# A change to a kernel

A Trainium2 kernel in raw Bass. Each change is traced through the code before it is run; then its result is given, and at the end why.

## The inputs

From the reference program:

~~~python
kernel_name = 'mk_adaln_d1_jaxref_r4_bb4f68'
~~~

The reference program's inputs, by name, type and shape:

~~~text
L0_attn_x: float32 [8, 2048, 256]
L0_attn_Wq: float32 [256, 1024]
L0_attn_Wk: float32 [256, 1024]
L0_attn_Wv: float32 [256, 1024]
L0_attn_Wo: float32 [1024, 256]
L0_attn_Wa: float32 [256, 16]
L0_attn_ba: float32 [16]
L0_ffn_gate_W: float32 [256, 8]
L0_ffn_gate_b: float32 [8]
L0_ffn_expert_W: float32 [8, 256, 256]
L0_ffn_expert_b: float32 [8, 256]
L0_c: float32 [8, 256]
L0_wmod: float32 [256, 1536]
~~~

## The kernel

This version passes the check below. Parts that the changes do not touch are left out, as marked.

~~~python
import concourse.bass as bass
from concourse import mybir
from contextlib import ExitStack
F32 = mybir.dt.float32
F32R = mybir.dt.float32r
ALU = mybir.AluOpType
ACT = mybir.ActivationFunctionType
AX_X = mybir.AxisListType.X
BATCH, SEQ, D = 8, 2048, 256
HEADS, DH = 16, 64
P_DIM = HEADS * DH
EXPERTS = 8
# ... lines 13 to 19 left out
CH = 128
CK = 64
SLICE = CH // 4
NCH = 4
GT = CH * NCH
NCK = GT // CK
NG = BATCH * SEQ // GT
GPB = SEQ // GT
KT = D // 128
PAIRS = HEADS // 2
PT = P_DIM // 128
VW = DH + 1
LO = 32
ROWS_B = 64
def after(eng, sem, count):
    if isinstance(count, int) and count <= 0:
        return
    eng.wait_ge(sem, count)
def exists(T):
    return not isinstance(T, int) or 0 <= T < NG
def leads(T):
    return isinstance(T, int) and T == -1
# ... lines 42 to 49 stand in the diff
    return (job, T + ahead, s if ahead == 0 else 1 - s, k) if exists(T + ahead) else (None, T, s, k)
def batch_row(T):
    b = T // GPB if isinstance(T, int) else T >> (GPB.bit_length() - 1)
    return b if isinstance(b, int) else b.with_bounds(min_val=0, max_val=BATCH - 1)
def attention_steps(eng, step):
    for T in (-1, 0, 1):
        for u in range(PAIRS):
# ... lines 57 to 61 left out
    for T in (NG - 2, NG - 1):
# ... lines 63 to 68 left out
    for T in range(GPB):
# ... lines 70 to 73 left out
    for T in range(NG - GPB, NG):
        group(T, T % GPB)
def adaln_block(nc, x, Wq, Wk, Wv, Wo, Wa, ba, gate_W, gate_b, expert_W, expert_b, c, wmod, out):
    tokens = x.rearrange("b (g c p) d -> (b g) p c d", p=CH, c=NCH)
    out_tokens = out.rearrange("b (g c p) d -> (b g) p c d", p=CH, c=NCH)
    x1_dram = nc.dram_tensor("x1_dram", [NG, CH, NCH, D], F32, kind="Internal").ap()
    rows_dram = nc.dram_tensor("rows_dram", [2, 2, PAIRS, 2, GT], F32, kind="Internal").ap()
    gates_dram = nc.dram_tensor("gates_dram", [2, BATCH, D], F32, kind="Internal").ap()
    with ExitStack() as keep:
        mod = keep.enter_context(nc.sbuf_tensor("mod", [128, 4, KT, BATCH], F32))
        ident = keep.enter_context(nc.sbuf_tensor("ident", [128, 128], F32))
# ... lines 85 to 91 stand in the diff
    with ExitStack() as ctx:
        def sb(name, shape, dt=F32):
            return ctx.enter_context(nc.sbuf_tensor(name, shape, dt))
        def sem(name):
            return ctx.enter_context(nc.semaphore(name))
# ... lines 97 to 103 left out
        ga = sb("ga", [128, BATCH, D])
        eye8 = sb("eye8", [128, NCK, CK])
        first = sb("chunk_first", [128, 1])
        later = sb("chunk_later", [128, 1])
        bound = sb("bound", [128, NG // 2])
        neg_bound = sb("neg_bound", [128, NG // 2])
        half_neg = sb("half_neg", [128, NCH])
        silu_t = sb("silu_t", [128, KT, BATCH])
# ... lines 112 to 117 stand in the diff
        rstd = sb("rstd", [128, NCH])
        h32 = sb("h32", [128, KT, GT])
        h_hi = [sb(f"h_hi{i}", [128, KT, GT + CK], F32R) for i in range(2)]
        h_lo = [sb(f"h_lo{i}", [128, KT, GT + CK], F32R) for i in range(2)]
        v_sb = sb("v_sb", [128, NCH, HEADS, VW])
# ... lines 123 to 125 left out
        a_row = sb("a_row", [HEADS, GT])
        lam_row = sb("lam_row", [HEADS, GT])
        a_bc = [sb(f"a_bc{i}", [128, GT]) for i in range(2)]
        lam_bc = [sb(f"lam_bc{i}", [128, GT]) for i in range(2)]
# ... lines 130 to 137 stand in the diff
        kd_sb = sb("kd_sb", [128, NCH, 128])
        s_mid = sb("s_mid", [128, 2, NCK - 1, VW])
        carry = sb("carry", [128, 2, PAIRS, VW])
        den = sb("den", [128, 2, NCH])
        rden = sb("rden", [128, 2, NCH])
        o_sb = sb("o_sb", [128, NCH, 128])
# ... lines 144 to 155 stand in the diff
        silu_e = sem("silu_e"); silu_step = sem("silu_step"); silu_ps = sem("silu_ps"); siluT_ready = sem("siluT_ready")
        mod_ps = sem("mod_ps"); mod_ready = sem("mod_ready"); gates_step = sem("gates_step")
        gates_stored = sem("gates_stored"); ga_loaded = sem("ga_loaded"); ba_ready = sem("ba_ready")
        x_loaded = sem("x_loaded"); res_loaded = sem("res_loaded"); x1_stored = sem("x1_stored")
        ln_step = sem("ln_step"); var_ready = sem("var_ready"); rstd_ready = sem("rstd_ready"); xn_ready = sem("xn_ready")
        hT_ps = sem("hT_ps"); h32_ready = sem("h32_ready"); h_hi_ready = sem("h_hi_ready"); h_lo_ready = sem("h_lo_ready")
        z_ps = sem("z_ps"); zb_ready = sem("zb_ready"); z_exp = sem("z_exp"); a_step = sem("a_step"); a_ready = sem("a_ready")
        arow_ps = sem("arow_ps"); a_row_ready = sem("a_row_ready"); lam_row_ready = sem("lam_row_ready")
        rows_stored = sem("rows_stored"); rows_seen = sem("rows_seen"); a_loaded = [sem(f"a_loaded{i}") for i in range(2)]; lam_loaded = [sem(f"lam_loaded{i}") for i in range(2)]
        v_ps = sem("v_ps"); v_ready = sem("v_ready")
        wo_ps = sem("wo_ps"); wo_scaled = sem("wo_scaled"); x1_ready = sem("x1_ready")
        stats_seen = sem("stats_seen"); norm_seen = sem("norm_seen"); inputs_seen = sem("inputs_seen")
        q_ps = sem("q_ps"); q_exp = sem("q_exp"); q_neg = sem("q_neg"); q_ready = sem("q_ready")
        k_ps = sem("k_ps"); k_exp = sem("k_exp"); k_neg = sem("k_neg"); k_ready = sem("k_ready")
# ... lines 170 to 183 stand in the diff
        def kept(t, raw):
            return [(wide(t[:, i * (t.shape[1] // len(raw)):(i + 1) * (t.shape[1] // len(raw)), :], "k n"), r) for i, r in enumerate(raw)]
        big_w = [(w_hi["wq"], w_lo["wq"], [v_flat[:, 0:W]]), (w_hi["wv"], w_lo["wv"], [v_flat[:, W:2 * W]]),
                 (w_hi["wk"], w_lo["wk"], [p_flat, qk_flat]),
                 (wo_hi[:, 0:PT // 2, :], wo_lo[:, 0:PT // 2, :], [res_flat]),
                 (wo_hi[:, PT // 2:, :], wo_lo[:, PT // 2:, :], [qs_flat])]
        LOADS = [1, 8, 2, 1, 1]
        SPLIT_AT = {0: (WQ,), 1: (WV,), 3: (WK,), 4: (WO0, WO1)}
# ... lines 192 to 195 left out
        def place(hd, ch):
            m = (ch - hd) % NCK
            return m % 2, m // 2
        def v_col(p, hd):
            return p // 4 * 8 + hd * 4 + p % 4
        block = ctx.enter_context(nc.Block())
        @block.sync
        def _(sp):
# ... lines 204 to 208 left out
            for half in range(2):
                for kt in range(KT):
                    sp.dma_start(wmod_part[half][kt], wm[:, kt, half * 3 * D:(half + 1) * 3 * D]).then_inc(wmod_loaded, 16)
            def load_weight(n, src):
                raws = big_w[n][2]
                rows = src.shape[0] // len(raws)
                for i, raw in enumerate(raws):
                    sp.dma_start(raw.rearrange("p (k n) -> p k n", n=src.shape[1]),
                                 src[i * rows:(i + 1) * rows].rearrange("(k p) n -> p k n", p=128)).then_inc(w_loaded[n], 16)
            load_weight(WQ, Wq)
            wv_heads = Wv.rearrange("(k p) (b q h d) -> k b h p q d", p=128, b=2, q=PAIRS // 2, h=2)
            for kt in range(KT):
                for half in range(2):
                    for hd in range(2):
                        at = kt * P_DIM + (half * 2 + hd) * (P_DIM // 4)
                        sp.dma_start(big_w[WV][2][0][:, at:at + P_DIM // 4].rearrange("p (q d) -> p q d", d=DH),
                                     wv_heads[kt, half, hd]).then_inc(w_loaded[WV], 16)
# ... lines 226 to 233 left out
            def store_rows(T, sT):
# ... lines 235 to 243 left out
                for hd in range(2):
                    sp.dma_start(rows_dram[sT, 1, :, hd, :], lam_row[hd * PAIRS:(hd + 1) * PAIRS, :]).then_inc(rows_stored, 16)
                sp.wait_ge(rows_stored, (T + 1) * 16 * ROW_STORES)
                sp.sem_inc(rows_seen)
            def step(T, s, u):
                Tb, pb, b = unit(T, u, 2)
                Tn, pn, n4 = unit(T, u, 4)
                sn = s if u + 4 < PAIRS else 1 - s
                if u == 1 and exists(T - 1):
                    after(sp, x1_ready, T * 2)
                    sp.dma_start(x1_dram[bass.ds(T - 1, 1)].rearrange("g p c d -> (g p) c d"), x_res[:, :, :])\
                      .then_inc(x1_stored, 16)
                if u == 1 and exists(T):
                    if isinstance(T, int) and T == 0:
                        sp.wait_ge(lo_split, WO0 + 1)
# ... lines 259 to 265 stand in the diff
                if u == 4 and exists(T + 1):
                    store_rows(T + 1, 1 - s)
                if exists(Tn):
                    slot = pn % 2
                    if exists(Tb):
                        sp.wait_ge(decay_ready, b + 1)
                    for half in range(2):
                        sp.dma_start(a_bc[slot][half * CK:(half + 1) * CK, :], rows_dram[sn, 0, pn, half].partition_broadcast(CK))\
                          .then_inc(a_loaded[slot], 16)
                    if exists(Tb):
                        sp.wait_ge(state_step, (b + 1) * NCK)
# ... lines 277 to 281 left out
            sp.wait_ge(x1_ready, 2 * NG)
            sp.dma_start(x1_dram[NG - 1], x_res[:, :, :]).then_inc(x1_stored, 16)
            sp.wait_ge(x1_stored, 16 * NG)
        @block.gpsimd
        def _(pool):
# ... lines 287 to 301 stand in the diff
            pool.memset(neg_bound[:, :], 0.0).then_inc(fills, 1)
            pool.memset(first[:, :], 0.0).then_inc(fills, 1)
            pool.memset(later[:, :], 1.0).then_inc(fills, 1)
            pool.memset(half_neg[:, :], -0.5).then_inc(consts_ready, 1)
            pool.wait_ge(fills, 6)
            pool.memset(bound[:, :].rearrange("p (r e) -> p r e", e=2)[:, :, 1:2], BIG).then_inc(consts_ready, 1)
            pool.memset(neg_bound[:, :].rearrange("p (r e) -> p r e", e=2)[:, :, 1:2], -BIG).then_inc(consts_ready, 1)
            pool.affine_select(out=ident[:, :], in_=ident[:, :], compare_op=ALU.not_equal, fill=1.0, base=0,
                               pattern=[[-1, 128]], channel_multiplier=1).then_inc(consts_ready, 1)
            for t, fill, pattern in ((eye8[:, :, :], 1.0, [[0, NCK], [-1, CK]]), (first[:, :], 1.0, [[-1, 1]]), (later[:, :], 0.0, [[-1, 1]])):
                pool.affine_select(out=t, in_=t, compare_op=ALU.not_equal, fill=fill, base=0, pattern=pattern,
                                   channel_multiplier=1).then_inc(fills, 1)
            pool.wait_ge(fills, 9)
# ... lines 315 to 322 stand in the diff
                pool.tensor_tensor(h_lo[s][:, kt, 0:GT], h32[:, kt, :], h_hi[s][:, kt, 0:GT].bitcast(F32), ALU.subtract)
                pool.tensor_tensor(h_lo[s][:, kt, GT:GT + CK], h32[:, kt, 0:CK], h_hi[s][:, kt, GT:GT + CK].bitcast(F32),
                                   ALU.subtract).then_inc(h_lo_ready, 1)
            def add_residual(T, j):
                if j == 0:
# ... lines 328 to 362 stand in the diff
            act.wait_ge(small_loaded, 16 * SMALL)
            act.activation(c_e, c_sb, ACT.Exp, scale=-1.0).then_inc(silu_e, 1)
            def split_weight(n):
                hi, _, raws = big_w[n]
                act.wait_ge(w_loaded[n], 16 * LOADS[n])
                for part, raw in kept(hi, raws):
                    ins = act.activation(part, raw, ACT.Copy)
                ins.then_inc(hi_split, 1)
            def v_out(T, half, t):
                act.wait_ge(v_ps, T * 8 + half * NCH + t + 1)
                hs = half * (HEADS // 2)
                act.activation(v_sb[:, t, hs:hs + HEADS // 2, 0:DH],
                               DENSE[:, :].rearrange("p (h d) -> p h d", d=DH), ACT.Copy).then_inc(v_ready, 1)
            def h_out(T, s):
                act.wait_ge(hT_ps, T * 2 + 2)
                act.wait_ge(mod_ready, 2)
                b = batch_row(T)
                for kt in range(KT):
                    act.activation(h32[:, kt, :], HT[kt][:, :], ACT.Identity, bias=mod[:, 0, kt, bass.ds(b, 1)],
                                   scale=mod[:, 1, kt, bass.ds(b, 1)]).then_inc(h32_ready, 1)
                for kt in range(KT):
                    act.wait_ge(h32_ready, T * 2 + kt + 1)
                    act.activation(h_hi[s][:, kt, 0:GT], h32[:, kt, :], ACT.Copy)
                    act.activation(h_hi[s][:, kt, GT:GT + CK], h32[:, kt, 0:CK], ACT.Copy).then_inc(h_hi_ready, 1)
            def dense_out(T, s, u, part):
# ... lines 388 to 392 left out
                if job == "a":
                    act.wait_ge(arow_ps, of + 1)
                    after(act, rows_stored, of * 16 * ROW_STORES)
                    act.activation(a_row[:, :], DENSE[0:HEADS, :], ACT.Copy).then_inc(a_row_ready, 1)
# ... lines 397 to 401 left out
            def step(T, s, u):
                n = T * PAIRS + u
                Ta, _, a = unit(T, u, 3)
# ... lines 405 to 409 left out
                if exists(T):
                    after(act, oT_lo_ready, n)
                    act.wait_ge(oT_ps, n + 1)
                    act.activation(oT32[:, :], K[:, :], ACT.Copy).then_inc(oT32_ready, 1)
                    act.activation(oT_hi[:, u, :], K[:, :], ACT.Copy).then_inc(oT_hi_ready, 1)
                dense_out(T, s, u, 1)
# ... lines 416 to 422 stand in the diff
                    if isinstance(Ta, int) and a == 0:
# ... lines 424 to 429 stand in the diff
                                                 KTR[:, hd, t * CK:(t + 1) * CK], ACT.Copy,
                                                 scale=decay[:, hd, t, CK - 1:CK])
                    ins.then_inc(kd_ready, 1)
            attention_steps(act, step)
        @block.tensor
        def _(pe):
            pe.wait_ge(consts_ready, 7)
            pe.wait_ge(silu_step, 3)
            for kt in range(KT):
                mm = pe.transpose(DENSE[:, kt * BATCH:(kt + 1) * BATCH], c_e[:, kt * 128:(kt + 1) * 128],
                                  ident[0:BATCH, 0:BATCH])
            mm.then_inc(silu_ps, 1)
# ... lines 442 to 450 left out
            for g in range(2):
                for k2 in range(KT):
                    mm = pe.matmul(GATES[0:BATCH, g * D:(g + 1) * D], silu_t[:, k2, :],
                                   wmod_part[g][k2][:, 2 * D:3 * D], start=(k2 == 0), stop=(k2 == KT - 1))
            mm.then_inc(mod_ps, 1)
            pe.wait_ge(mod_ready, 3)
            pe.wait_ge(gates_step, 3)
            def three_pass(dst, pairs):
                last = len(pairs) - 1
                for n, (s_hi, s_lo, m_hi, m_lo) in enumerate(pairs):
                    pe.matmul(dst, s_hi, m_hi, start=(n == 0), stop=False)
                    pe.matmul(dst, s_hi, m_lo, start=False, stop=False)
                    mm = pe.matmul(dst, s_lo, m_hi, start=False, stop=(n == last))
                return mm
            def project(Tn, sn, p, w, dst, done):
                h, l = h_hi[sn], h_lo[sn]
                cols = slice(p * 128, (p + 1) * 128)
# ... lines 468 to 475 stand in the diff
                        mm = pe.transpose(HT[kt][:, ch * CH:(ch + 1) * CH], xn[:, ch, kt * 128:(kt + 1) * 128], ident[:, :])
# ... lines 477 to 482 stand in the diff
                            mm = pe.matmul(DENSE[at:at + SLICE, ch * HEADS:(ch + 1) * HEADS],
                                           h32[:, kt, ch * CH + at:ch * CH + at + SLICE],
                                           wa[:, kt, :].rearrange("p (q h) -> p h q", h=2),
                                           start=(kt == 0), stop=(kt == KT - 1))
                mm.then_inc(z_ps, 1)
            def arow_job(T):
                pe.wait_ge(a_ready, T + 1)
                pe.wait_ge(v_ready, T * 8 + 1)
                for ch in range(NCH):
                    mm = pe.transpose(DENSE[0:ROWS_B + HEADS, ch * CH:(ch + 1) * CH], a_cols[:, ch, :], ident[:, :])
                mm.then_inc(arow_ps, 1)
            def v_job(T, s, half, t):
                n = T * 8 + half * NCH + t
                if half == 0 and t == 0:
                    pe.wait_ge(zb_ready, T + 1)
# ... lines 498 to 503 stand in the diff
                else:
                    pe.wait_ge(v_ready, n)
                if isinstance(T, int) and T == 0 and n == 0:
                    pe.wait_ge(lo_split, WV + 1)
                pe.wait_ge(h_lo_ready, T * 2 + 2)
                for hd in range(2):
                    tok = slice(t * CH + hd * CK, (t + 1) * CH + hd * CK)
                    cols = slice((half * 2 + hd) * (P_DIM // 4), (half * 2 + hd + 1) * (P_DIM // 4))
                    mm = three_pass(DENSE[:, hd * D:(hd + 1) * D],
                                    [(h_hi[s][:, kt, tok], h_lo[s][:, kt, tok], w_hi["wv"][:, kt, cols],
                                      w_lo["wv"][:, kt, cols]) for kt in range(KT)])
                mm.then_inc(v_ps, 1)
            def wo_job(T, j):
                if j == 0:
                    after(pe, v_ready, T * 8 + (13 if exists(T + 1) else 8))
                    pe.wait_ge(oT_lo_ready, T * PAIRS + PAIRS - 1)
                    if isinstance(T, int) and T == 0:
                        pe.wait_ge(lo_split, WO1 + 1)
                else:
                    pe.wait_ge(wo_scaled, T * 2 + 1)
                for pt in range(PT):
                    if j == 0 and pt == PT - 1:
                        pe.wait_ge(oT_lo_ready, T * PAIRS + PAIRS)
                    for i in range(2):
                        tok = slice((2 * j + i) * CH, (2 * j + i + 1) * CH)
# ... lines 529 to 531 left out
                        mm = pe.matmul(dst, oT_lo[:, pt, tok], wo_hi[:, pt, :], start=False, stop=(pt == PT - 1 and i == 1))
                mm.then_inc(wo_ps, 1)
# ... lines 534 to 545 left out
            def step(T, s, u):
                n = T * PAIRS + u
                Tc, pc, c = unit(T, u, 1)
                Tb, pb, b = unit(T, u, 2)
                Ta, pa, a = unit(T, u, 3)
# ... lines 551 to 557 stand in the diff
                        pe.wait_ge(lo_split, WK + 1)
                    after(pe, oT_hi_ready, a - 3)
# ... lines 560 to 568 stand in the diff
                        pe.wait_ge(k_ready, a + 1)
                    else:
                        after(pe, oT_hi_ready, n)
                    pe.wait_ge(o_ready, n + 1)
                    for t in range(NCH):
                        mm = pe.transpose(K[:, t * CH:(t + 1) * CH], o_sb[:, t, :], ident[:, :])
                    mm.then_inc(oT_ps, 1)
                dense_job(T, s, u, 1)
                if exists(Tc):
                    pe.wait_ge(qs_ready, c + 1)
                    pe.wait_ge(state_step, c * NCK + NCK - 1)
                    after(pe, o_ready, c)
                    pe.sem_inc(inputs_seen)
                    for ch in range(NCK):
                        state = carry[:, sc, pc, :] if ch == 0 else s_mid[:, pc % 2, ch - 1, :]
                        query = slice(ch * CK, (ch + 1) * CK)
                        for hd in range(2):
# ... lines 586 to 606 stand in the diff
                    pe.sem_inc(inputs_seen)
                    for ch in range(NCK):
                        for hd in range(2):
                            half, t = place(hd, ch)
# ... lines 611 to 640 stand in the diff
            dve.wait_ge(silu_e, 1)
            dve.tensor_scalar(c_e, c_e, 1.0, None, ALU.add).then_inc(silu_step, 1)
            dve.wait_ge(silu_step, 1)
            dve.reciprocal(c_e, c_e).then_inc(silu_step, 1)
            dve.wait_ge(silu_step, 2)
            dve.tensor_tensor(c_e, c_e, c_sb, ALU.mult).then_inc(silu_step, 1)
            dve.tensor_scalar(ba2[:, :].rearrange("p (h q) -> p q h", h=2), ba_raw[:, :].rearrange("p (q h) -> p q h", h=2),
                              DECAY_BIAS_SHIFT, None, ALU.add).then_inc(ba_ready, 1)
# ... lines 649 to 651 left out
            dve.wait_ge(consts_ready, 7)
            dve.memset(a_cols[:, :, :], 0.0)
            def split_weight(n):
                hi, lo, raws = big_w[n]
                dve.wait_ge(hi_split, n + 1)
                for (low, raw), (high, _) in zip(kept(lo, raws), kept(hi, raws)):
                    ins = dve.tensor_tensor(low, raw, high.bitcast(F32), ALU.subtract)
                ins.then_inc(lo_split, 1)
            def wo_out(T, s, j):
                b = batch_row(T)
# ... lines 662 to 670 stand in the diff
                    dve.wait_ge(x_loaded, T * 16 + 16)
                dve.bn_stats(stats[:, ch, :], x_in[:, ch, :]).then_inc(ln_step, 1)
            def ln_variance(T):
                after(dve, xn_ready, T)
                dve.wait_ge(ln_step, T * 8 + NCH)
                dve.sem_inc(stats_seen)
# ... lines 677 to 681 left out
            def z_out(T):
                dve.wait_ge(z_ps, T + 1)
                dve.wait_ge(ba_ready, 1)
                dve.tensor_tensor(a_tok[:, :, :], DENSE[:, 0:NCH * HEADS].rearrange("p (c h) -> p c h", h=HEADS),
                                  ba2[:, :].unsqueeze(1).to_broadcast([128, NCH, HEADS]), ALU.add).then_inc(zb_ready, 1)
            def sigmoid_step(T, k):
                if k == 0:
                    dve.wait_ge(z_exp, T + 1)
                    dve.tensor_scalar(a_tok[:, :, :], a_tok[:, :, :], 1.0, None, ALU.add).then_inc(a_step, 1)
# ... lines 691 to 699 left out
            def decay_products(T):
# ... lines 701 to 703 left out
                dve.tensor_tensor_scan(lam_row[:, :], a_row[:, :], DENSE[ROWS_B:ROWS_B + HEADS, :], 0.0,
                                       ALU.mult, ALU.add).then_inc(lam_row_ready, 1)
# ... lines 706 to 713 left out
            def chain(Tb, sb_, pb, b):
                entry, nb = carry[:, sb_, pb, :], pb % 2
                if sb_ == 0 and not (isinstance(Tb, int) and Tb == 0):
                    i = Tb >> 1
                    dve.tensor_scalar(entry, entry, bound[:, bass.ds(i, 1)], neg_bound[:, bass.ds(i, 1)],
                                      ALU.min, ALU.max).then_inc(entry_clamped, 1)
                    dve.wait_ge(entry_clamped, Tb * (PAIRS // 2) - PAIRS + pb + 1)
                if isinstance(Tb, int) and b == 0:
                    dve.wait_ge(carry_ready, 1)
                dve.wait_ge(lam_loaded[nb], (Tb * (PAIRS // 2) + pb // 2 + 1) * 32)
                dve.wait_ge(u_ps, b + 1)
                for ch in range(NCK):
                    src = entry if ch == 0 else s_mid[:, nb, ch - 1, :]
# ... lines 727 to 732 stand in the diff
                n = T * PAIRS + u
                Tc, pc, c = unit(T, u, 1)
                Tb, pb, b = unit(T, u, 2)
                Ta, pa, a = unit(T, u, 3)
                na = pa % 2
                sb_ = s if u + 2 < PAIRS else 1 - s
                if exists(Ta):
                    dve.wait_ge(k_exp, a + 1)
                    dve.scalar_tensor_tensor(k_sb, K[:, :], 1.0, k_sb, ALU.add, ALU.max).then_inc(k_ready, 1)
                    dve.wait_ge(q_exp, a + 1)
                    dve.scalar_tensor_tensor(q_sb, Q[:, :], 1.0, q_sb, ALU.add, ALU.max).then_inc(q_ready, 1)
                    after(dve, p_ready, a)
                    dve.wait_ge(a_loaded[na], (Ta * (PAIRS // 2) + pa // 2 + 1) * 32)
                    dve.tensor_tensor_scan(decay[:, :, :, :].rearrange("p h t i -> p (h t i)"), a_bc[na][:, :],
                                           eye8[:, :, :].rearrange("p c i -> p (c i)"), 0.0, ALU.mult, ALU.add).then_inc(decay_ready, 1)
# ... lines 748 to 754 left out
                if exists(Tc):
                    dve.wait_ge(num_ps, c + 1)
                    num = NUM[:, :, 0:NCH * VW].rearrange("p h (c v) -> p h c v", v=VW)
                    after(dve, oT_ps, c)
                    dve.tensor_scalar(den[:, :, :].unsqueeze(3), num[:, :, :, DH:VW], DEN_EPS, None, ALU.add)\
                       .then_inc(den_step, 1)
                    dve.wait_ge(den_step, 2 * c + 1)
                    dve.reciprocal(rden[:, :, :], den[:, :, :]).then_inc(den_step, 1)
# ... lines 763 to 781 stand in the diff
            ln_variance(0)
            dve.wait_ge(mod_ps, 1)
            mods = MODS[:, 0:MOD_A * KT * BATCH].rearrange("p (m k b) -> p m k b", k=KT, b=BATCH)
            for m in range(MOD_A):
                dve.tensor_scalar(mod[:, m, :, :], mods[:, m, :, :], float(m % 2), None, ALU.add)\
# ... lines 787 to 793 left out
            dve.scalar_tensor_tensor(gates, gates_sign, -1.0, gates, ALU.add, ALU.mult).then_inc(gates_step, 1)
            attention_steps(dve, step)
def expert_phase(nc, x1_dram, gates_dram, gate_W, gate_b, expert_W, expert_b, out_tokens, mod, ident, bank):
# ... lines 797 to 799 left out
    EB_ROWS = 2 * LO + EXPERTS
    BLOCK_ADDS = 2 * EB
    with ExitStack() as ctx:
        def sb(name, shape, dt=F32):
            return ctx.enter_context(nc.sbuf_tensor(name, shape, dt))
        def sem(name):
            return ctx.enter_context(nc.semaphore(name))
# ... lines 807 to 812 left out
        gb = sb("gb", [128, BATCH, D])
# ... lines 814 to 816 left out
        xn = sb("xn2", [128, NCH, D])
# ... lines 818 to 831 left out
        HT, GATE, BIAS = bank[3][:, 0, :], bank[3][:, 1, :], [bank[4][:, i, :] for i in range(2)]
        loaded = sem("e_loaded"); eb_loaded = sem("eb_loaded"); ew_loaded = [sem(f"ew_loaded{i}") for i in range(EXPERTS // EB)]; gb_loaded = sem("gb_loaded"); hi_split = sem("e_hi_split"); lo_split = sem("e_lo_split")
# ... lines 834 to 837 left out
        hT_ps = sem("h2T_ps"); h32_ready = sem("h2_32_ready"); h_hi_ready = sem("h2_hi_ready"); h_lo_ready = sem("h2_lo_ready")
# ... lines 839 to 881 left out
        def _(pool):
# ... lines 883 to 887 left out
            def result(T, s, pair):
# ... lines 889 to 894 left out
                rows = x1[s][:, 2 * pair:2 * pair + 2, :]
# ... lines 896 to 942 left out
        def _(pe):
            def y_block(T, s, j):
# ... lines 945 to 949 left out
                for i in range(2):
                    y = Y[2 * (j % 2) + i]
                    tok = slice((2 * pair + i) * CH, (2 * pair + i + 1) * CH)
                    after(pe, y_added, T * ADDS + (j - 1) * BLOCK_ADDS - 1 + i)
                    for kt in range(KT):
                        pe.matmul(y[:, :], h[:, kt, tok], ew_hi[:, kt, ex, :], start=(kt == 0), stop=False)
                        pe.matmul(y[:, :], h[:, kt, tok], ew_lo[:, kt, ex, :], start=False, stop=False)
                        mm = pe.matmul(y[:, :], l[:, kt, tok], ew_hi[:, kt, ex, :], start=False, stop=(kt == KT - 1))
                    mm.then_inc(y_ps, 1)
            def transpose_h(Tn, kt):
                pe.wait_ge(xn_ready, Tn + 1)
                after(pe, h32_ready, Tn * 2 + kt)
                for ch in range(NCH):
                    mm = pe.transpose(HT[:, ch * CH:(ch + 1) * CH], xn[:, ch, kt * 128:(kt + 1) * 128], ident[:, :])
                mm.then_inc(hT_ps, 1)
            def gate(Tn):
# ... lines 966 to 969 left out
                for ch in range(NCH):
                    for kt in range(KT):
                        for at in range(0, CH, SLICE):
                            mm = pe.matmul(GATE[at:at + SLICE, ch * EXPERTS:(ch + 1) * EXPERTS],
# ... lines 974 to 976 left out
            def transpose_comb(Tn):
                pe.wait_ge(comb_split, Tn * 2 + 2)
                for ch in range(NCH):
                    mm = pe.transpose(GATE[0:EB_ROWS, ch * CH:(ch + 1) * CH], comb_cols[:, ch, :].bitcast(F32), ident[:, :])
                mm.then_inc(combT_ps, 1)
            def biases(T):
# ... lines 983 to 986 left out
                for j in range(2):
                    for i in range(2):
                        ch = 2 * j + i
                        mm = pe.matmul(BIAS[j][:, i * D:(i + 1) * D], combT[:, ch * CH:(ch + 1) * CH], eb[:, :],
# ... lines 991 to 1010 left out
        def _(dve):
# ... lines 1012 to 1018 left out
            def add(T, s, m):
# ... lines 1020 to 1032 left out
            def ln_stats(Tn, xs, ch):
                if ch == 0:
                    dve.wait_ge(x1_loaded[xs], (Tn - xs) * (16 // GPB) + 16)
                dve.bn_stats(stats[:, ch, :], x1[xs][:, ch, :]).then_inc(ln_step, 1)
# ... lines 1037 to 1045 left out
            def ln_apply(Tn, xs):
                dve.wait_ge(rstd_ready, Tn + 1)
                after(dve, hT_ps, Tn * 2)
                for ch in range(NCH):
                    ins = dve.tensor_scalar(xn[:, ch, :], x1[xs][:, ch, :], mean_var[:, ch, 0:1], rstd[:, ch:ch + 1],
                                            ALU.subtract, ALU.mult)
                ins.then_inc(xn_ready, 1)
            def h_low(Tn, sn):
                for kt in range(KT):
                    dve.wait_ge(h_hi_ready, Tn * 2 + kt + 1)
                    dve.tensor_tensor(h_lo[sn][:, kt, :], h32[:, kt, :], h_hi[sn][:, kt, :].bitcast(F32), ALU.subtract)\
                       .then_inc(h_lo_ready, 1)
# ... lines 1058 to 1164 left out
~~~

## The check

Each version is built for the chip and then run in the instruction-level simulator with its race detector on. The run must end, and the outputs must be finite and agree with the reference within bounds. A version can fail by a data race, a semaphore race, a deadlock, NaN or inf, wrong values, a read of memory that it has not written, or a refusal by the build. The simulator fills memory that was never written with NaN and refuses most reads of bytes that still belong to an earlier tile.

## Change 1, to the kernel above

~~~diff
--- before.py
+++ after.py
@@ -42,8 +42,8 @@
 def unit(T, u, ahead):
     Tn, p = (T, u + ahead) if u + ahead < PAIRS else (T + 1, u + ahead - PAIRS)
     return Tn, p, Tn * PAIRS + p
-DENSE_JOBS = {(0, 0): ("wo", -1, 1), (0, 1): ("v", 0, 5), (1, 0): ("v", 0, 6), (1, 1): ("v", 0, 7), (2, 0): ("h", 1, 0),
-              (3, 0): ("z", 1, 0), (3, 1): ("v", 1, 0), (4, 0): ("a", 1, 0), (4, 1): ("v", 1, 1), (5, 0): ("v", 1, 2),
+DENSE_JOBS = {(0, 0): ("wo", -1, 1), (0, 1): ("v", 0, 5), (1, 0): ("v", 0, 6), (1, 1): ("h", 1, 0), (2, 0): ("v", 0, 7),
+              (2, 1): ("z", 1, 0), (3, 0): ("v", 1, 0), (3, 1): ("a", 1, 0), (4, 0): ("v", 1, 1), (5, 0): ("v", 1, 2),
               (6, 0): ("v", 1, 3), (7, 0): ("v", 1, 4), (7, 1): ("wo", 0, 0)}
 def dense_at(T, s, u, part):
     job, ahead, k = DENSE_JOBS.get((u, part), (None, 0, 0))
@@ -85,7 +85,7 @@
         def psum(name, shape):
             return keep.enter_context(nc.psum_tensor(name, shape, F32))
         single = [psum(f"bank{i}", [128, 512]) for i in range(2)]
-        bank = single + [psum(name, [128, 2, 512]) for name in ("bank_scores", "bank_states", "bank_nums")]
+        bank = single + [psum(name, [128, 2, 512]) for name in ("bank_scores", "bank_dense", "bank_nums")]
         attention_phase(nc, tokens, Wq, Wk, Wv, Wo, Wa, ba, c, wmod, x1_dram, gates_dram, rows_dram, mod, ident, bank)
         expert_phase(nc, x1_dram, gates_dram, gate_W, gate_b, expert_W, expert_b, out_tokens, mod, ident, bank)
 def attention_phase(nc, tokens, Wq, Wk, Wv, Wo, Wa, ba, c, wmod, x1_dram, gates_dram, rows_dram, mod, ident, bank):
@@ -112,6 +112,7 @@
         x_in = sb("x_in", [128, NCH, D])
         x_res = sb("x_res", [128, NCH, D])
         xn = sb("xn", [128, NCH, D])
+        xo = sb("xo", [128, 2, D])
         stats = sb("stats", [128, NCH, 6])
         mean_var = sb("mean_var", [128, NCH, 2])
         var_eps = sb("var_eps", [128, NCH])
@@ -130,8 +131,8 @@
         oT_hi = sb("oT_hi", [128, PT, GT], F32R)
         oT_lo = sb("oT_lo", [128, PT, GT], F32R)
         oT32 = sb("oT32", [128, GT])
-        qk_sb = sb("qk_sb", [128, 2, GT])
-        q_sb, k_sb = qk_sb[:, 0, :], qk_sb[:, 1, :]
+        qk_sb = sb("qk_sb", [128, CK + 2 * GT])
+        eye, q_sb, k_sb = qk_sb[:, 0:CK], qk_sb[:, CK:CK + GT], qk_sb[:, CK + GT:CK + 2 * GT]
         qs_sb = sb("qs_sb", [128, 2, GT])
         decay = sb("decay", [128, 2, NCH, CK])
         p_sb = sb("p_sb", [128, 2, 2, NCH, CK])
@@ -144,12 +145,15 @@
         c_sb, c_e = h32[0:BATCH, 0, 0:D], h32[0:BATCH, 0, D:2 * D]
         gates = kd_sb[0:BATCH, :, :].rearrange("b c n -> b (c n)").rearrange("b (s d) -> b s d", s=2)
         gates_sign = o_sb[0:BATCH, :, :].rearrange("b c n -> b (c n)").rearrange("b (s d) -> b s d", s=2)
-        Q, K, SCORES, UPAIR, NUM = bank
-        DENSE = SCORES[:, 1, :]
+        Q, K, SCORES, EXTRA, NUM = bank
+        U_REST, DENSE = EXTRA[:, 0, :], EXTRA[:, 1, :]
         KTR, S = SCORES[:, :, 0:GT // 2], SCORES[:, :, GT // 2:GT]
-        HT = [DENSE, UPAIR[:, 0, :]]
+        HT = [U_REST, DENSE]
         MODS, GATES = SCORES[:, 0, :], NUM[:, 0, :]
-        U = [UPAIR[:, ch % 2, ch // 2 * VW:(ch // 2 + 1) * VW] for ch in range(NCK)]
+        KTR_S = SCORES[:, :, :].rearrange("p h (x t i) -> p h x t i", x=2, t=NCH)
+        U_IN_NUM = 6
+        U = [NUM[:, ch % 2, (NCH + ch // 2) * VW:(NCH + ch // 2 + 1) * VW] if ch < U_IN_NUM
+             else U_REST[:, (ch - U_IN_NUM) * VW:(ch - U_IN_NUM + 1) * VW] for ch in range(NCK)]
         wmod_loaded = sem("wmod_loaded"); small_loaded = sem("small_loaded"); w_loaded = [sem(f"w_loaded{i}") for i in range(5)]
         hi_split = sem("hi_split"); lo_split = sem("lo_split")
         consts_ready = sem("consts_ready"); carry_ready = sem("carry_ready"); ones_ready = sem("ones_ready"); fills = sem("fills")
@@ -170,14 +174,14 @@
         decay_ready = sem("decay_ready"); qs_ready = sem("qs_ready")
         s_ps = sem("s_ps"); p_ready = sem("p_ready")
         kd_ready = sem("kd_ready")
-        u_ps = sem("u_ps"); entry_clamped = sem("entry_clamped"); state_step = sem("state_step")
+        u_ps = sem("u_ps"); u_last_ps = sem("u_last_ps"); eye_ready = sem("eye_ready"); entry_clamped = sem("entry_clamped"); state_step = sem("state_step")
         inter_ps = sem("inter_ps"); num_ps = sem("num_ps"); den_step = sem("den_step"); o_ready = sem("o_ready")
         oT_ps = sem("oT_ps"); oT32_ready = sem("oT32_ready"); oT_hi_ready = sem("oT_hi_ready"); oT_lo_ready = sem("oT_lo_ready")
         def wide(t, dims):
             return t.rearrange(f"p {dims} -> p ({dims})")
         v_flat = wide(v_sb[:, :, :, :], "c h v")
         p_flat = wide(p_sb[:, :, :, :, :], "a h t i")
-        qk_flat, qs_flat, res_flat = wide(qk_sb[:, :, :], "a n"), wide(qs_sb[:, :, :], "a n"), wide(x_res[:, :, :], "c d")
+        qk_flat, qs_flat, res_flat = qk_sb[:, CK:CK + 2 * GT], wide(qs_sb[:, :, :], "a n"), wide(x_res[:, :, :], "c d")
         wmod_part = [[p_flat[:, 0:3 * D], qk_flat[:, 0:3 * D]], [qs_flat[:, 0:3 * D], res_flat[:, 0:3 * D]]]
         W = KT * P_DIM
         WQ, WV, WK, WO0, WO1 = range(5)
@@ -259,7 +263,7 @@
                     after(sp, x1_stored, T * 16)
                     sp.dma_start(x_res[:, :, :], tokens[bass.ds(T, 1)].rearrange("g p c d -> (g p) c d"))\
                       .then_inc(res_loaded, 16)
-                if u == 2 and exists(T + 2):
+                if u == 1 and exists(T + 2):
                     sp.wait_ge(xn_ready, T + 2)
                     sp.dma_start(x_in[:, :, :], tokens[bass.ds(T + 2, 1)].rearrange("g p c d -> (g p) c d"))\
                       .then_inc(x_loaded, 16)
@@ -287,15 +291,16 @@
             def reciprocal_deviation(T):
                 pool.wait_ge(var_ready, T + 1)
                 pool.tensor_tensor(rstd[:, :], var_eps[:, :], half_neg[:, :], ALU.pow).then_inc(rstd_ready, 1)
-            def ln_apply(T):
-                pool.wait_ge(rstd_ready, T + 1)
-                after(pool, x1_ready, T * 2 - 2)
-                after(pool, hT_ps, T * 2)
-                pool.sem_inc(norm_seen)
-                for ch in range(NCH):
+            def ln_apply(T, chunks):
+                if chunks[0] == 0:
+                    pool.wait_ge(rstd_ready, T + 1)
+                    after(pool, hT_ps, T * 2)
+                    pool.sem_inc(norm_seen)
+                for ch in chunks:
                     ins = pool.tensor_scalar(xn[:, ch, :], x_in[:, ch, :], mean_var[:, ch, 0:1], rstd[:, ch:ch + 1],
                                              ALU.subtract, ALU.mult)
-                ins.then_inc(xn_ready, 1)
+                if chunks[-1] == NCH - 1:
+                    ins.then_inc(xn_ready, 1)
             pool.memset(ident[:, :], 0.0).then_inc(fills, 1)
             pool.memset(eye8[:, :, :], 0.0).then_inc(fills, 1)
             pool.memset(bound[:, :], 0.0).then_inc(fills, 1)
@@ -315,8 +320,10 @@
             for t, fill, pattern in ((eye8[:, :, :], 1.0, [[0, NCK], [-1, CK]]), (first[:, :], 1.0, [[-1, 1]]), (later[:, :], 0.0, [[-1, 1]])):
                 pool.affine_select(out=t, in_=t, compare_op=ALU.not_equal, fill=fill, base=-CK, pattern=pattern,
                                    channel_multiplier=1).then_inc(consts_ready, 1)
+            pool.wait_ge(consts_ready, 6)
+            pool.tensor_copy(eye, eye8[:, 0, :]).then_inc(eye_ready, 1)
             reciprocal_deviation(0)
-            ln_apply(0)
+            ln_apply(0, range(NCH))
             pool.memset(carry[:, :, :, :], 0.0).then_inc(carry_ready, 1)
             def h_low(T, s, kt):
                 pool.wait_ge(h_hi_ready, T * 2 + kt + 1)
@@ -328,35 +335,37 @@
                     pool.wait_ge(res_loaded, (T + 1) * 16)
                 pool.wait_ge(wo_scaled, T * 2 + j + 1)
                 rows = x_res[:, 2 * j:2 * j + 2, :]
-                pool.tensor_tensor(rows, rows, xn[:, 2 * j:2 * j + 2, :], ALU.add).then_inc(x1_ready, 1)
+                pool.tensor_tensor(rows, rows, xo[:, :, :], ALU.add).then_inc(x1_ready, 1)
             def step(T, s, u):
                 n = T * PAIRS + u
                 Ta, pa, a = unit(T, u, 3)
                 na = pa % 2
-                if u == 0 and exists(T + 1) and not leads(T):
-                    reciprocal_deviation(T + 1)
+                if u == 0 and exists(T - 1):
+                    add_residual(T - 1, 0)
+                if exists(T - 1) and (u == 1 or (u == 0 and not exists(T))):
+                    add_residual(T - 1, 1)
                 if exists(T):
                     pool.wait_ge(oT32_ready, n + 1)
                     pool.wait_ge(oT_hi_ready, n + 1)
                     pool.tensor_tensor(oT_lo[:, u, :], oT32[:, :], oT_hi[:, u, :].bitcast(F32), ALU.subtract).then_inc(oT_lo_ready, 1)
-                if u == 0 and exists(T - 1):
-                    add_residual(T - 1, 0)
-                    add_residual(T - 1, 1)
-                if u == 1 and exists(T + 1) and not leads(T):
-                    ln_apply(T + 1)
-                if leads(T) and u == 4:
-                    pool.wait_ge(lo_split, WV + 1)
-                    pool.memset(v_sb[:, :, :, DH:VW], 1.0).then_inc(ones_ready, 1)
-                if u == 2 and exists(T + 1):
-                    for kt in range(KT):
-                        h_low(T + 1, 1 - s, kt)
                 if exists(Ta):
                     if isinstance(Ta, int) and a == 0:
                         pool.wait_ge(lo_split, WO1 + 1)
                     pool.wait_ge(lam_loaded[na], (Ta * (PAIRS // 2) + pa // 2 + 1) * 32)
-                    after(pool, num_ps, a - 1)
+                    after(pool, inter_ps, a - 1)
                     pool.wait_ge(q_ready, a + 1)
                     pool.tensor_tensor(qs_sb[:, na, :], lam_bc[na][:, :], q_sb, ALU.mult).then_inc(qs_ready, 1)
+                if u == 7 and exists(T + 2):
+                    reciprocal_deviation(T + 2)
+                    ln_apply(T + 2, (0, 1))
+                if u == 0 and exists(T + 1) and not leads(T):
+                    ln_apply(T + 1, (2, 3))
+                if u == 1 and exists(T + 1):
+                    for kt in range(KT):
+                        h_low(T + 1, 1 - s, kt)
+                if leads(T) and u == 4:
+                    pool.wait_ge(lo_split, WV + 1)
+                    pool.memset(v_sb[:, :, :, DH:VW], 1.0).then_inc(ones_ready, 1)
             attention_steps(pool, step)
         @block.scalar
         def _(act):
@@ -416,7 +425,7 @@
                 if leads(T):
                     for k in SPLIT_AT.get(u, ()):
                         split_weight(k)
-                if u == 3 and exists(T + 1):
+                if u == 2 and exists(T + 1):
                     act.wait_ge(zb_ready, T + 2)
                     act.activation(a_tok[:, :, :], a_tok[:, :, :], ACT.Exp, scale=-1.0).then_inc(z_exp, 1)
                 if exists(Ta):
@@ -424,6 +433,7 @@
                         act.wait_ge(gates_stored, 16)
                     act.wait_ge(decay_ready, a + 1)
                     act.wait_ge(s_ps, a + 1)
+                    after(act, u_last_ps, a)
                     for t in range(NCH):
                         for hd in range(2):
                             ins = act.activation(kd_sb[:, t, hd * DH:(hd + 1) * DH],
@@ -468,8 +478,8 @@
                 three_pass(dst[:, :], [(w_hi[w][:, kt, cols], w_lo[w][:, kt, cols], h[:, kt, 0:GT], l[:, kt, 0:GT])
                                        for kt in range(KT)]).then_inc(done, 1)
             def h_job(T):
-                after(pe, v_ready, T * 8)
-                after(pe, state_step, ((T - 1) * PAIRS + 4) * NCK)
+                after(pe, v_ready, T * 8 - 1)
+                after(pe, state_step, ((T - 1) * PAIRS + 3) * NCK)
                 pe.wait_ge(xn_ready, T + 1)
                 for kt in range(KT):
                     for ch in range(NCH):
@@ -477,6 +487,7 @@
                     mm.then_inc(hT_ps, 1)
             def z_job(T):
                 pe.wait_ge(h32_ready, T * 2 + 2)
+                after(pe, v_ready, T * 8)
                 for ch in range(NCH):
                     for kt in range(KT):
                         for at in range(0, CH, SLICE):
@@ -498,6 +509,10 @@
                 elif half == 0 and t == 1:
                     pe.wait_ge(a_row_ready, T + 1)
                     pe.wait_ge(lam_row_ready, T + 1)
+                elif half == 1 and t == 3:
+                    if exists(T + 1):
+                        pe.wait_ge(h32_ready, T * 2 + 4)
+                    pe.wait_ge(v_ready, n)
                 elif half == 1 and t == 1:
                     after(pe, wo_scaled, T * 2)
                     pe.wait_ge(v_ready, n)
@@ -551,7 +566,6 @@
                 sa = s if u + 3 < PAIRS else 1 - s
                 sc = s if u + 1 < PAIRS else 1 - s
                 rows = [slice(i * CK, (i + 1) * CK) for i in range(2)]
-                free = a if exists(Ta) or not isinstance(Ta, int) else max(0, min(a, NG * PAIRS))
                 if exists(Ta):
                     pe.wait_ge(h_lo_ready, Ta * 2 + 2)
                     if isinstance(Ta, int) and a == 0:
@@ -560,9 +574,6 @@
                     project(Ta, sa, pa, "wk", K, k_ps)
                     after(pe, q_ready, a)
                     project(Ta, sa, pa, "wq", Q, q_ps)
-                if dense_at(T, s, u, 0)[0]:
-                    after(pe, kd_ready, free)
-                    after(pe, p_ready, free)
                 dense_job(T, s, u, 0)
                 if exists(T):
                     if exists(Ta):
@@ -586,21 +597,6 @@
                             mm = pe.matmul(NUM[rows[ch % 2], hd, ch // 2 * VW:(ch // 2 + 1) * VW], qs_sb[rows[hd], pc % 2, query],
                                            state[rows[hd], :], start=(ch < 2), stop=False)
                     mm.then_inc(inter_ps, 1)
-                if exists(Tb):
-                    pe.wait_ge(kd_ready, b + 1)
-                    if isinstance(Tb, int) and b == 0:
-                        pe.wait_ge(ones_ready, 1)
-                    pe.wait_ge(v_ready, Tb * 8 + (NCH if pb < PAIRS // 2 else 2 * NCH))
-                    after(pe, state_step, b * NCK)
-                    if u == 2 and exists(T + 1):
-                        pe.wait_ge(h32_ready, (T + 2) * 2)
-                    pe.sem_inc(inputs_seen)
-                    for ch in range(NCK):
-                        for hd in range(2):
-                            half, t = place(hd, ch)
-                            mm = pe.matmul(U[ch][rows[hd], :], kd_sb[rows[half], t, rows[hd]], v_sb[rows[half], t, v_col(pb, hd), :],
-                                           start=True, stop=True)
-                    mm.then_inc(u_ps, 1)
                 if exists(Tc):
                     pe.wait_ge(inter_ps, c + 1)
                     pe.wait_ge(p_ready, c + 1)
@@ -611,30 +607,43 @@
                             mm = pe.matmul(NUM[rows[ch % 2], hd, ch // 2 * VW:(ch // 2 + 1) * VW], p_sb[rows[half], pc % 2, hd, t, :],
                                            v_sb[rows[half], t, v_col(pc, hd), :], start=False, stop=(ch >= NCK - 2))
                     mm.then_inc(num_ps, 1)
+                def entering(chunks, done):
+                    for ch in chunks:
+                        for hd in range(2):
+                            half, t = place(hd, ch)
+                            mm = pe.matmul(U[ch][rows[hd], :], kd_sb[rows[half], t, rows[hd]], v_sb[rows[half], t, v_col(pb, hd), :],
+                                           start=True, stop=True)
+                    mm.then_inc(done, 1)
+                if exists(Tb):
+                    pe.wait_ge(kd_ready, b + 1)
+                    if isinstance(Tb, int) and b == 0:
+                        pe.wait_ge(ones_ready, 1)
+                    pe.wait_ge(v_ready, Tb * 8 + (NCH if pb < PAIRS // 2 else 2 * NCH))
+                    after(pe, state_step, b * NCK)
+                    after(pe, o_ready, max(b - 1, 0) if isinstance(b, int) else b - 1)
+                    if u == 1 and exists(T + 1):
+                        pe.wait_ge(h32_ready, (T + 1) * 2 + 1)
+                    pe.sem_inc(inputs_seen)
+                    entering(range(NCK - 1), u_ps)
                 if exists(Ta):
                     pe.wait_ge(k_ready, a + 1)
                     pe.wait_ge(q_ready, a + 1)
-                    if u in (0, 1, 5, 6) or (u in (3, 4) and exists(T + 1)):
-                        last = {0: 6, 1: 8, 3: 9, 4: 10, 5: 11, 6: 12}[u]
-                        pe.wait_ge(v_ready, T * 8 + last)
-                    if u == 2 and exists(T + 1):
-                        pe.wait_ge(h32_ready, (T + 2) * 2)
-                    if u == 7 and exists(T):
-                        pe.wait_ge(wo_scaled, T * 2 + 1)
-                    elif u == 7:
-                        pe.wait_ge(v_ready, T * 8 + 13)
+                    after(pe, kd_ready, a)
+                    after(pe, p_ready, a)
+                    if isinstance(Ta, int) and a == 0:
+                        pe.wait_ge(eye_ready, 1)
                     pe.sem_inc(inputs_seen)
                     for ch in range(NCK):
+                        eye_q = qk_sb[:, 0:2 * (ch + 1) * CK].rearrange("p (x i) -> p x i", x=2)[:, :, 0:CK]
                         for hd in range(2):
                             half, t = place(hd, ch)
-                            pe.matmul(KTR[rows[half], hd, t * CK:(t + 1) * CK], k_sb[rows[hd], ch * CK:(ch + 1) * CK], ident[rows[hd], rows[hd]],
-                                      start=True, stop=True)
-                    for ch in range(NCK):
-                        tok = slice(ch * CK, (ch + 1) * CK)
-                        for hd in range(2):
-                            half, t = place(hd, ch)
-                            mm = pe.matmul(S[rows[half], hd, t * CK:(t + 1) * CK], k_sb[rows[hd], tok], q_sb[rows[hd], tok], start=True, stop=True)
+                            mm = pe.matmul(KTR_S[rows[half], hd, :, t, :], k_sb[rows[hd], ch * CK:(ch + 1) * CK], eye_q[rows[hd], :, :],
+                                           start=True, stop=True)
                     mm.then_inc(s_ps, 1)
+                if exists(Tb):
+                    pe.wait_ge(u_ps, b + 1)
+                    pe.sem_inc(inputs_seen)
+                    entering((NCK - 1,), u_last_ps)
             attention_steps(pe, step)
         @block.vector
         def _(dve):
@@ -662,9 +671,9 @@
                 if j == 0 and isinstance(T, int) and T == 0:
                     dve.wait_ge(ga_loaded, 16)
                 dve.wait_ge(wo_ps, T * 2 + j + 1)
-                after(dve, x1_ready, T * 2)
+                after(dve, x1_ready, T * 2 + j)
                 gb = ga[:, bass.ds(b, 1), :].to_broadcast([128, 2, D])
-                dve.tensor_tensor(xn[:, 2 * j:2 * j + 2, :], DENSE[:, :].rearrange("p (c d) -> p c d", d=D), gb,
+                dve.tensor_tensor(xo[:, :, :], DENSE[:, :].rearrange("p (c d) -> p c d", d=D), gb,
                                   ALU.mult).then_inc(wo_scaled, 1)
             def ln_stats(T, ch):
                 if ch == 0:
@@ -727,6 +736,8 @@
                     dst = s_mid[:, nb, ch, :] if ch < NCK - 1 else carry[:, 1 - sb_, pb, :]
                     if ch:
                         dve.wait_ge(state_step, b * NCK + ch)
+                    if ch == U_IN_NUM:
+                        dve.wait_ge(u_last_ps, b + 1)
                     dve.scalar_tensor_tensor(dst, src, lam_bc[nb][:, (ch + 1) * CK - 1:(ch + 1) * CK], U[ch],
                                              ALU.mult, ALU.add).then_inc(state_step, 1)
             def step(T, s, u):
@@ -763,19 +774,19 @@
                     dve.wait_ge(den_step, 2 * c + 2)
                     dve.tensor_tensor(o_sb[:, :, :].rearrange("p c (h d) -> p h c d", d=DH), num[:, :, :, 0:DH],
                                       rden[:, :, :].unsqueeze(3).to_broadcast([128, 2, NCH, DH]), ALU.mult).then_inc(o_ready, 1)
-                if u == 3 and exists(T + 1):
+                if u == 2 and exists(T + 1):
                     sigmoid_step(T + 1, 0)
                 if exists(Ta):
                     dve.wait_ge(decay_ready, a + 1)
                     dve.wait_ge(kd_ready, a + 1)
                     dve.tensor_tensor(p_sb[:, na, :, :, :].rearrange("p h t i -> p h (t i)"), S,
                                       decay[:, :, :, :].rearrange("p h t i -> p h (t i)"), ALU.mult).then_inc(p_ready, 1)
-                if u == 3 and exists(T + 1):
+                if u == 2 and exists(T + 1):
                     sigmoid_step(T + 1, 1)
                     sigmoid_step(T + 1, 2)
-                if u >= NCH and exists(T + 2):
-                    ln_stats(T + 2, u - NCH)
-                    if u == PAIRS - 1:
+                if 3 <= u < 3 + NCH and exists(T + 2):
+                    ln_stats(T + 2, u - 3)
+                    if u == 2 + NCH:
                         ln_variance(T + 2)
             for ch in range(NCH):
                 ln_stats(0, ch)
~~~

### Trace

**Step 1. Hunks in order.**
- `DENSE_JOBS`: h to (1,1), v7 to (2,0), z to (2,1), v0 to (3,0), a to (3,1).
- The second two-bank PSUM tensor is renamed.
- `xo` is added, 2048 B per partition. `qk_sb` grows 256 B for `eye`.
- `DENSE` leaves the score banks for `EXTRA[:,1]`. U0-5 go to `NUM`, U6-7 to `U_REST`; `HT` is `[U_REST, DENSE]`.
- New semaphores `u_last_ps`, `eye_ready`; `qk_flat` skips `eye`.
- SP loads `x_in` at u=1.
- Pool: `ln_apply` is split (u=7, then u=0), `add_residual` is split, `qs_sb` waits on `inter_ps`, `h_low` is at u=1.
- ACT: exponential at u=2; `kd_sb` waits on `u_last_ps`.
- PE: changed waits in h, z and v7; entering-state matmuls follow num, chunk 7 last; KTR and S share a matmul.
- DVE: `xo` output, a wait at chunk 6, sigmoid at u=2, statistics at u=3..6.

**Step 2. Do the PSUM columns fit?** Numerators use 4*65 = 260 columns of each NUM bank. U0-5 use slots 4..6, columns 260..454, below 512. U6-7 use columns 0..129 of `U_REST`. `KTR_S` is 2*4*64 = 512 per bank; x=0 is the old KTR range and x=1 the old S range.

**Step 3. Is the combined moving operand right?** For ch=0, `qk_sb[:, 0:128]` splits into eye and columns 64..127, which are q 0..63. For ch=7 the range is 0:1024, and x=1 starts at 512, which is 64+7*64. The extent is within 1088. Both operands start at `rows[hd]`, and the output is 2*64 columns within one bank. `eye8[:,0,:]` has its diagonal at p=i and p=i+64, so both 64-row halves are identities. Consts count 5 is the second eye8 select, and Pool waits for 6 before copying. PE waits `eye_ready` at a=0. The weight and wmod loads go through `qk_flat`, which starts at CK, so they miss eye.

**Step 4. Can U be written into NUM while DVE reads numerators?** PE waits `after(pe, o_ready, max(b - 1, 0)...)`. With c=b-1, that proves only unit c-1's output, although num(c) has just been produced. A collision is suspected. DVE's read of num(c) is in its Tc block. `chain` is called from none of the printed step lines; the printed tail after Tc has no call. The call therefore sits in lines 748 to 754, ahead of Tc. It waits `u_ps, b + 1`, which fires after chunks 0..6. DVE's numerator read thus follows the NUM writes by its own program order, and the previous numerator read is covered by o_ready >= b-1. Closed, resting on that placement.

**Step 5. Next writes to NUM.** The next step's inter(c) has c equal to the old b. It waits `state_step, c * NCK + NCK - 1`, so chunks 0..6 have been consumed. Only chunk 7 may still be in flight, and it lies in U_REST. `after(pe, o_ready, c)` frees the numerators. The start flags of U clear NUM bits only after num's group finished, and inter with ch<2 opens the next group on both partition halves of both banks.

**Step 6. Row tiles in one bank.** The Trainium skill's PSUM page says concurrent writes from different row tiles of one tiling mode into one bank and quadrant collide. For NUM bank 0, num writes rows 0 from tile 0 and rows 1 from tile 1; even U chunks do the same. For bank 1, num uses tiles 1 and 0, and odd U chunks match. Inter uses tile hd for both halves, separated from num by `inter_ps` and from U by `state_step`. In U_REST, chunk 6 uses tiles 0/1 and chunk 7 uses 1/0, a real conflict if concurrent. PE has `wait_ge(u_ps, b + 1)` before chunk 7, which closes it. In the score banks, bank hd always takes tile hd.

**Step 7. U_REST readers.** DVE reads chunk 6 only after `u_last_ps, b + 1`, so chunk 7's write cannot meet it. Unit b's chunk 6 waits `state_step b*8`. h_job(T+1) at u=1 waits state_step (8T+3)*8, the end of unit 8T+2, last written at u=0. Entering at u=1 then waits `h32_ready (T+1)*2+1`, the kt=0 read of U_REST.

**Step 8. DENSE sequence.** h waits v_ready 8(T+1)-1, so v6 is out. v7 waits h32_ready 2T+4, so HT[1] is out. z waits v_ready 8(T+1). v0 waits `zb_ready`. a waits one v_ready. v1 waits both row semaphores. The wo pair and v5 keep their waits. The removed kd/p waits guarded DENSE inside SCORES; the S block now has `kd_ready, a` and `p_ready, a` itself.

**Step 9. Is v_sb overwritten early?** v0 now runs at (3,0) and overwrites pairs 0..3. Their last reader, num of pair 3, ran at u=2, and chunk 7 of pair 3 at u=1. The skill's TensorE page says matmuls complete in order, so v_ps covers both. v3 at (6,0) precedes entering of the next pair 0 at u=6.

**Step 10. Deadlock around chunk 7.** PE step u runs U0-6(b), S(a), then U7(b). S(a) waits k/q_ready(a), issued by DVE before chain, and kd/p of a-1 from the previous step. ACT kd(a) waits s_ps(a) and u_last_ps >= a, both in PE step u. DVE chain then finishes, and p(a) waits for kd(a). No cycle appears.

**Step 11. Layer norm pipeline.** At T=-1: SP loads group 1 at u=1 after xn_ready 1; statistics at u=3..6; Pool applies chunks 0,1 at u=7 after hT_ps 2; chunks 2,3 at T=0 u=0. PE's h at (0,1,1) needs xn_ready 2. SP's next load at T=0 u=1 needs the same count. ln_variance(T+2) waits xn_ready T+2, so mean_var is free. A middle trip shifts alike. Near the end `exists(T + 2)` and `exists(T + 1)` stop the halves consistently.

**Step 12. xo.** wo_out j=0 waits x1_ready 2T, j=1 waits 2T+1. Pool's first addition is at u=0 of the next group and the second at u=1, or at u=0 when T is past the end. The first addition needs only j=0, so there is no cycle. SP's store at u=1 needs the second, which is ahead of Pool's other u=1 work.

**Step 13. Other Pool buffers.** qs_sb slot a%2 was last read by inter(a-2), and `inter_ps` >= a-1 is that count. kd_sb is covered by u_last_ps a. h_low at u=1 waits for ACT's h_hi, produced after PE's h in the same step; PE needs only Pool's u=0 work for that.

**Step 14. Hidden lines.** DVE's dispatch of z and a is left out. A hard-coded u would hang, but nothing printed shows one; ACT's `dense_out(T, s, u, part)` takes its slot as arguments. The space total cannot be formed; growth is 2304 B.

**Step 15. Weighing.** No printed line yields a fault. The riskiest access is U into NUM beside numerator reads, closed by `dve.wait_ge(u_ps, b + 1)` ahead of the Tc block together with the o_ready wait. The second riskiest is chunk 7 in U_REST, closed by PE's wait on `u_ps`. The forecast is a pass, with residual risk in the unseen dispatch lines and space.

Verdict before the run: it passes the check (chance of passing: 80 in 100).

### Result

The version passed the check. It also gave the right result on a Trainium2 chip.

## Why change 1 passed

A near version failed with a data race:

~~~text
RaceCondition: Single-core race (core 0)
WRITE(kd_sb) without proper synchronization with prior op READ(kd_sb) which is PE instruction #185, but this WRITE is only synchronized with PE instructions through #184.
Prior Instruction I-2917 :  PE Matmult out=[dt.float32@bank_dense_set+65:[[1024, 64], [1, 65]]] in=[dt.float32@v_sb_set+269360:[[4160, 64], [1, 65]], dt.float32@kd_sb_set+33152:[[512, 64], [1, 64]]] start_tensor_calc=True stop_tensor_calc=True tile_size=(64, 64) tile_position=(64, 0) 
[cut]
~~~

From that version to this one:

~~~diff
--- before.py
+++ after.py
@@ -343,5 +343,5 @@
                 if u == 0 and exists(T - 1):
                     add_residual(T - 1, 0)
-                if u == 1 and exists(T - 1):
+                if exists(T - 1) and (u == 1 or (u == 0 and not exists(T))):
                     add_residual(T - 1, 1)
                 if exists(T):
@@ -434,4 +434,5 @@
                     act.wait_ge(decay_ready, a + 1)
                     act.wait_ge(s_ps, a + 1)
+                    after(act, u_last_ps, a)
                     for t in range(NCH):
                         for hd in range(2):
~~~

The easiest thing to break was the reuse of `kd_sb`. Chunk 7 of the entering state for unit b is now issued by `entering((NCK - 1,), u_last_ps)`, after the matmul that raises `s_ps` for unit a = b+1. ACT's wait `act.wait_ge(s_ps, a + 1)` therefore no longer covers PE's last reads of `kd_sb`. In the old order all of U stood before S, so `s_ps` covered them, given the Trainium skill's statement that matmuls complete in program order.

The near version lacked `after(act, u_last_ps, a)`. Its message names a write to `kd_sb` against PE instruction #185, ordered only through #184. That matmul writes `bank_dense_set+65` from `tile_position=(64, 0)`. In the code this is chunk 7, hd=0, in the second `U_REST` slot. The part of the message that is shown names no writing instruction. The printed write into `kd_sb` inside the attention steps is ACT's activation, and the added wait stands directly ahead of it. Count a of `u_last_ps` means units 0 to a-1 are finished, which is exactly what that activation needs. No cycle forms, because of `kd_ready` S and chunk 7 need only earlier units, and the `k_ready` and `q_ready` of unit a that S waits for are issued by DVE before `chain`.

The other changed hunk, the second residual at u == 0 past the last group, is not tied to this message. What it prevents alone is not run.

The trace in hindsight. Step 13 decides it, with "kd_sb is covered by u_last_ps a"; step 10 shows that this wait makes no cycle. The closure is right but brief, and step 15 ranks two other accesses as riskier. Step 4 rested on the `chain` call in left-out lines, step 14 on the left-out dispatch of z and a and on a space total that could not be formed. The build and the clean run settle space and the dispatch; they also show no race between U and the numerator reads in NUM. The separate chip run gave the right result.

To carry over. When part of a group of matmuls is moved behind the matmul whose semaphore released their input buffer, check that the buffer's next writer is also ordered after the moved part, for instance by a wait on a semaphore raised by the moved part or by a later matmul; here that is `u_last_ps`, at the count of the previous unit.
